# A change to a kernel

A Trainium2 kernel in raw Bass. Each change is traced through the code before it is run; then its result is given, and at the end why.

## The inputs

From the reference program:

~~~python
kernel_name = 'mk_macaron_d2_jaxref_r8_9ac717'
~~~

The reference program's inputs, by name, type and shape:

~~~text
L0_attn_x: float32 [1, 2048, 128]
L0_attn_Wq: float32 [128, 128]
L0_attn_bq: float32 [128]
L0_attn_Wk: float32 [128, 128]
L0_attn_bk: float32 [128]
L0_attn_Wv: float32 [128, 128]
L0_attn_bv: float32 [128]
L0_attn_Wo: float32 [128, 128]
L0_attn_bo: float32 [128]
L0_attn_qk_scale: float32 [1, 1, 1, 1]
L0_ffn_gate_W: float32 [8, 128]
L0_ffn_expert_W: float32 [8, 128, 128]
L0_ffn_out_W: float32 [128, 128]
L1_attn_Wqkv: float32 [384, 128]
L1_attn_bqkv: float32 [384]
L1_attn_Wout: float32 [128, 128]
L1_attn_bout: float32 [128]
L1_ffn_group_centroids: float32 [8, 128]
L1_ffn_expert_centroids: float32 [32, 128]
L1_ffn_bias: float32 [32]
L1_ffn_wg: float32 [32, 128, 256]
L1_ffn_wu: float32 [32, 128, 256]
L1_ffn_wd: float32 [32, 256, 128]
L1_ffn_sg: float32 [128, 256]
L1_ffn_su: float32 [128, 256]
L1_ffn_sd: float32 [256, 128]
~~~

## The kernel

This version passes the check below. Parts that the changes do not touch are left out, as marked.

~~~python
from contextlib import ExitStack
from collections import namedtuple
import numpy as np
import concourse.bass as bass
from concourse import mybir
F32 = mybir.dt.float32
BF16 = mybir.dt.bfloat16
I32 = mybir.dt.int32
U32 = mybir.dt.uint32
ALU = mybir.AluOpType
ACT = mybir.ActivationFunctionType
AX = mybir.AxisListType
P = 128
NTOK = 2048
NT = NTOK // P
CH = 512
NCH = NTOK // CH
TPC = CH // P
LN_EPS = 1e-5
E0 = 8
TOP_P = 0.3
NH = 16
HD = P // NH
QUADS = NH // 4
ITERS = QUADS * NCH
VW = HD + 1
PRING = 8
ACC, SIDE = 6, 7
PERIOD = QUADS * NT
RSLOT = 3
STEPS = 2 * NT
ZW = 1088
NORM_EPS = 1e-6
RUNS_K = ((0, 3), (0, 2), (0, 1))
RUNS_Q = ((0, 3), (1, 3), (2, 3))
SHIFT_ROW = 6 * HD
Q_ROWS = SHIFT_ROW + 2
BOUND_MAX = 40.0
MAX_STEPS = ITERS * 4 * TPC
NE = 32
NG = 8
TOPG = NG // 2
TOPK = 4
HID = 256
CAP = int(NTOK / NE * TOPK * 1.25)
RT = (CAP + P - 1) // P
BUF = RT * P
ROWS = NE * BUF
TAIL = CAP - (RT - 1) * P
RING = 4
GT = 2
NORMS = (0, 1, 4)
FAR = float(2 * ROWS)
PW = P + 2 * TOPK
C_ID, C_G, C_U, C_ONE, C_SUM, C_SPREAD = 0, 128, 256, 384, 512, 544
C_I8 = C_SPREAD + NCH * P
C_I32 = C_I8 + NG
C_BASE = C_I32 + NE
C_RES = C_BASE + NE
C_DEST = C_RES + NT
C_ROW = C_DEST + NT * TOPK
C_END = C_ROW + RT
S_PERM, S_ROT, S_PAD = 0, 128, 256
S_END = S_PAD + QUADS * P
def row_of(h, d):
    return 4 * HD * (h // 4) + 4 * d + h % 4
# ... lines 67 to 97 left out
def build(nc, a, consts_d, setup_d, cos_d, sin_d, out, stages=6):
    ctx = ExitStack()
    assert stages > 0
    with ctx:
        def sb(name, shape, dt=F32):
            return ctx.enter_context(nc.sbuf_tensor(name, shape, dt))
        def sem(name):
            return ctx.enter_context(nc.semaphore(name))
        def sems(prefix, names):
            return namedtuple(prefix, names)(*[sem(f"{prefix}_{n}") for n in names.split()])
        X = sb("X", [P, NT, P])
        XNT = sb("XNT", [P, NTOK])
        Kt = sb("Kt", [P, NH // 2, NTOK], BF16)
        Qt = sb("Qt", [P, ITERS, 2, CH], BF16)
        Z = sb("Z", [P, ZW])
        RA = sb("RA", [P, 8192])
        RB = sb("RB", [P, 8192])
        V = sb("V", [P, NT, P])
        raw0 = V[:, NT - 10:NT - 8, :]
        raw = V[:, NT - 8:NT, :]
        CST = sb("CST", [P, C_END])
# ... lines 119 to 137 left out
        PS = ctx.enter_context(nc.psum_tensor("PS", [P, 8, CH], F32))
        RA16 = RA[:, :].bitcast(BF16)
        KP = RA16[:, 0:3 * NTOK].rearrange("p (s n) -> p s n", s=3)
        QP = RA16[:, 3 * NTOK:6 * NTOK].rearrange("p (s n) -> p s n", s=3)
        SHB = RA16[:, 6 * NTOK:7 * NTOK]
        MX = RA[:, 0:MAX_STEPS]
        MXT = RA16[:, 2 * MAX_STEPS:3 * MAX_STEPS].rearrange("p (a n) -> p a n", a=2)
        o = 3 * NTOK // 2
        COS, SIN = RA[:, o:o + NTOK], RA[:, o + NTOK:o + 2 * NTOK]
        AT = RA[:, 2 * NTOK:3 * NTOK].rearrange("p (q n) -> p q n", q=QUADS)
        wq_, wk_, t1_, t2_ = (RB[:, i * NTOK:(i + 1) * NTOK] for i in range(4))
        PR = RB[:, :].rearrange("p (s n) -> p s n", s=PRING)
        VQ = sb("VQ", [P, NT, NH, VW])
        WRING = sb("WRING", [P, RING, HID * 3])
        ws = sb("ws", [P, 2, HID])
        wsd = sb("wsd", [P, 2, P])
        ROOT = sb("ROOT", [P, 3, TPC])
        FF = sb("FF", [P, 3, TPC * E0])
        XNA = RB[:, 3 * NTOK:4 * NTOK].rearrange("p (t d) -> p t d", t=NT)
        RS = sb("RS", [P, CH])
        XNW = RA[:, 0:NT * PW].rearrange("p (t d) -> p t d", t=NT)
        XN = XNW[:, :, 0:P]
        GB = RB[:, :].rearrange("p (j d) -> p j d", j=NT * TOPK)
        o = NT * PW
        OH = RA[:, o:o + TOPK * TPC * NE]
# ... lines 163 to 165 left out
        XNC = RA[:, o:o + CH].rearrange("p (t d) -> p t d", t=TPC)
        assert o + CH <= 2 * NTOK
        SH = RA[:, 2 * NTOK:4 * NTOK].rearrange("p (k n) -> p k n", k=2)
        WR = V[:, :, :].rearrange("p a b -> p (a b)")
        o = 0
        XET = RB[:, o:o + 2 * CAP].rearrange("p (b n) -> p b n", b=2)
        o += 2 * CAP
        XE = RB[:, o:o + RING * RT * PW].rearrange("p (r c d) -> p r c d", r=RING, c=RT)
        o += RING * RT * PW
        HT = RB[:, o:o + 4 * CAP].rearrange("p (b k n) -> p b k n", b=2, k=2)
        o += 4 * CAP
        SIL = RB[:, o:o + 2 * CAP].rearrange("p (k n) -> p k n", k=2)
        o += 2 * CAP
        OB = RB[:, o:o + 2 * BUF].rearrange("p (b c d) -> p b c d", b=2, c=RT)
        assert o + 2 * BUF <= 4 * NTOK
        S40 = WR[:, 0:NT * (NG + NE)].rearrange("p (t e) -> p t e", t=NT)
        MSK = WR[:, 640:1152]
        POS = WR[:, 1152:1664]
        ESC = WR[:, 1664:1664 + P].rearrange("p (t g) -> p t g", t=NT)
# ... lines 185 to 194 left out
        UNUSED = WR[:, 1792:1792 + NE * RT]
        HITS = WR[:, 1888:1888 + NE * RT]
        HIT = sb("HIT", [P, RT, TOPK])
        DST = sb("DST", [P, 2, RT])
        DI = sb("DI", [P, 2, RT], U32)
        XD = nc.dram_tensor("expert_rows", (ROWS, PW), F32, kind="Internal").ap()
        YD = nc.dram_tensor("weighted_terms", (NTOK * TOPK, P), F32, kind="Internal").ap()
        ident = CST[:, C_ID:C_ID + P]
        CS = RB[:, 0:S_END]
        G = CST[:, C_G:C_G + P]
# ... lines 205 to 215 left out
        SET = sems("setup", "mm1 cp1 mm2 cp2 centroid_roots squares unit_centroids centroids_turned zero ones onesrow fill")
        NS = sems("n", "var std normalised in_psum turned")
        FS = sems("f", "gates shifted exps products banks_free")
        DS = sems("d", "out_projected normed in_psum turned logits members counted slots")
        SF = sems("sf", "normed in_psum turned")
        HS = sems("sh", "hidden silu down added")
        AS = {i: sems(f"a{i}", "projected squared banks_free squares head_sums roots spread unit high "
# ... lines 223 to 225 left out
        MS = {i: sems(f"m{i}", "rows_taken summed "
# ... lines 227 to 230 left out
        SK = sem("sk")
        SQ = [sem(f"sq{b}") for b in range(2)]
        LQ = [sem(f"lq{q}") for q in range(QUADS)]
        LX = [sem(f"lx{r}") for r in range(RING)]
        LW = [sem(f"lw{r}") for r in range(RING)]
        SO = [sem(f"so{b}") for b in range(2)]
        GA = [sem(f"ga{g}") for g in range(NT // GT)]
# ... lines 238 to 265 left out
        FIRST_IN = 16 * len(first_loads)
        ALL_IN = 16 * len(loads)
        KD = nc.dram_tensor("k_parts", (QUADS, SHIFT_ROW, 4, NTOK), BF16, kind="Internal").ap()
        QD = nc.dram_tensor("q_parts", (QUADS, Q_ROWS, 4, NTOK), BF16, kind="Internal").ap()
        MD = nc.dram_tensor("maxima", (MAX_STEPS, P), BF16, kind="Internal").ap()
        def attention_loads(eng, s, k_done, before):
            def write(q, parts, dram, runs, done):
                row = 0
                for lo, hi in runs:
                    n = hi - lo
                    eng.dma_start(dram[q, row:row + HD * n].rearrange("(s d) j n -> (d j) s n", s=n),
                                  parts[32 * q:32 * q + 32, lo:hi, :]).then_inc(done, 16)
                    row += HD * n
            def write_q(q):
                write(q, QP, QD, RUNS_Q, SQ[q % 2])
                eng.dma_start(QD[q, SHIFT_ROW], SHB[32 * q:32 * q + 4, :]).then_inc(SQ[q % 2], 16)
            def read_k(q):
                for j in range(4):
                    r0 = 64 * (j % 2)
                    eng.dma_start(Kt[r0:r0 + SHIFT_ROW, 2 * q + j // 2, :], KD[q, :, j, :]).then_inc(LQ[q], 16)
            def read_q(q):
                eng.wait_ge(SQ[q % 2], 64 * (q // 2 + 1) + 128 * before)
                for j in range(4):
                    r0 = 64 * (j % 2)
                    eng.dma_start(Qt[r0:r0 + Q_ROWS, NCH * q:NCH * q + NCH, j // 2, :],
                                  QD[q, :, j, :].rearrange("r (c n) -> r c n", c=NCH)).then_inc(LQ[q], 16)
# ... lines 292 to 306 left out
        QUAD_LOADED = 16 * 4 * 2
        def bound_is_large(eng, s):
            eng.wait_ge(s.flag, 2)
            return eng.value_load(flag[0:1, 0:1], min_val=0, max_val=1) > 0
        def maximum_loads(eng, s):
            with eng.If(bound_is_large(eng, s)):
                eng.wait_ge(s.maxima, MAX_STEPS + 3)
                eng.dma_start(MD.rearrange("(a r) p -> r a p", a=2), MXT).then_inc(s.maxima_in_qt, 16)
                eng.wait_ge(s.maxima_in_qt, 16)
                rows = MD.rearrange("(q c j t) p -> q j c (t p)", q=QUADS, c=NCH, j=4)
                for q in range(QUADS):
                    for j in range(4):
                        r = 64 * (j % 2) + SHIFT_ROW + 1
                        eng.dma_start(Qt[r:r + 1, NCH * q:NCH * q + NCH, j // 2, :], rows[q, j].unsqueeze(0)).then_inc(s.maxima_in_qt, 16)
                eng.wait_ge(s.maxima_in_qt, 16 * (1 + NH))
        @block.sync
        def _(sp):
            def routed_dmas(i):
# ... lines 325 to 329 left out
                def load_weights(e, r):
                    one = bass.ds(e, 1)
                    sp.dma_start(WRING[:, r, 0:HID], a["L1_ffn_wg"][one].rearrange("e d h -> d (e h)")).then_inc(LW[r], 16)
                    sp.dma_start(WRING[:, r, HID:2 * HID], a["L1_ffn_wu"][one].rearrange("e d h -> d (e h)")).then_inc(LW[r], 16)
                    sp.dma_start(WRING[:, r, 2 * HID:3 * HID].rearrange("p (k d) -> p k d", k=2),
                                 a["L1_ffn_wd"][one].rearrange("e (k p) d -> p (e k) d", p=P)).then_inc(LW[r], 16)
                def load_rows(e, r):
                    sp.dma_start(XE[:, r, :, :], XD[bass.ds(e * BUF, BUF)].rearrange("(c p) d -> p c d", p=P)
                                 ).then_inc(LX[r], 16)
                for r in range(RING):
                    load_weights(r, r)
                turns = 1 if i == 3 else 2
                sp.wait_ge(AS[i - 2 if i == 3 else i - 1].out_ready, ITERS)
                sp.wait_ge(s.scattered, 16 * NT * TOPK)
                for r in range(RING):
# ... lines 345 to 383 left out
            for i in range(stages):
                if i in AS:
                    attention_loads(sp, AS[i], *((1, 1) if i == 4 else (2, 0)))
                    maximum_loads(sp, AS[i])
                if i in MS:
                    routed_dmas(i)
# ... lines 390 to 397 left out
        def _(pool):
            nc.gpsimd.memset(Z[:, :], 0.0).then_inc(SET.zero, 1)
            nc.gpsimd.memset(SHB, 1.0).then_inc(SET.ones, 1)
            for i in range(stages):
                if i not in MS:
                    continue
                s = MS[i]
                if i == 3:
                    pool.wait_ge(SET.fill, 32)
                for j in range(NT * TOPK):
                    if j % (TPC * TOPK) == 0:
                        pool.wait_ge(DS.slots, j // (TPC * TOPK) + (1 if i == 3 else NCH + 1))
                    nc.gpsimd.indirect_dma_start(XD, bass.IndirectOffsetOnAxis(srow[:, j:j + 1], 0), XNW[:, j // TOPK, :],
                                                 None, bounds_check=ROWS - 1, oob_is_err=False).then_inc(s.scattered, 16)
                with pool.Fori(0, NE // 2) as u:
                    for b in range(2):
                        pool.wait_ge(s.destinations, 2 * u + (b + 1))
                        pool.wait_ge(s.results, 2 * u + (b + 1))
                        pool.sem_inc(s.go, 1)
                        for c in range(RT):
                            n_ = P if c < RT - 1 else TAIL
# ... lines 419 to 422 left out
        def _(dve):
            count = [0]
            def link(ins):
                count[0] += 1
                ins.then_inc(dch, 1)
                dve.wait_ge(dch, count[0])
# ... lines 429 to 457 left out
            def inverse_root(y, v):
                h, w = ROOT[:, 0, :].bitcast(I32), ROOT[:, 1, :]
                link(nc.vector.tensor_scalar(h, v.bitcast(I32), 1, None, ALU.logical_shift_right))
                link(nc.vector.tensor_scalar(y.bitcast(I32), h, -1.0, 1597463007.0, ALU.mult, ALU.add))
                for _ in range(3):
                    link(nc.vector.tensor_tensor(w, y, y, ALU.mult))
                    link(nc.vector.scalar_tensor_tensor(out=w, in0=w, scalar=-0.5, in1=v, op0=ALU.mult, op1=ALU.mult))
                    link(nc.vector.scalar_tensor_tensor(out=y, in0=w, scalar=1.5, in1=y, op0=ALU.add, op1=ALU.mult))
            def chunk_norm(c, dst, done):
                ts_ = slice(TPC * c, TPC * c + TPC)
                for t in range(TPC * c, TPC * c + TPC):
                    last = nc.vector.bn_stats(st[:, t, :], X[:, t, :])
                link(last)
                for t in range(TPC * c, TPC * c + TPC):
                    last = nc.vector.bn_aggr(mv[:, t, :], st[:, t, :])
                link(last)
                link(nc.vector.tensor_scalar(sm[:, 0, ts_], mv[:, ts_, 1], LN_EPS, None, ALU.add))
                inverse_root(sm[:, 2, ts_], sm[:, 0, ts_])
                for t in range(TPC):
                    tt = TPC * c + t
                    last = nc.vector.tensor_scalar(dst[:, t, :], X[:, tt, :], mv[:, tt, 0:1], sm[:, 2, tt:tt + 1],
                                                   ALU.subtract, ALU.mult)
                last.then_inc(done, 1)
            def ffn0(i):
# ... lines 482 to 488 left out
                nc.vector.tensor_tensor(ge, lg, sm[:, 3, :].unsqueeze(2).to_broadcast([P, NT, E0]),
                                        ALU.subtract).then_inc(s.shifted, 1)
                dve.wait_ge(s.exps, done + 1)
                link(nc.vector.tensor_reduce(sm[:, 4, :], pp, AX.X, ALU.add))
                link(nc.vector.reciprocal(sm[:, 5, :], sm[:, 4, :]))
# ... lines 494 to 514 left out
            def set_flag(s, a, b):
                nc.vector.tensor_tensor(km[:, 7:8], a, b, ALU.mult).then_inc(s.flag, 1)
                dve.wait_ge(s.flag_row, 1)
                link(nc.vector.tensor_reduce(km[0:1, 6:7], PS[0:1, 0, 0:P], AX.X, ALU.max))
                nc.vector.tensor_scalar(flag[:, :], km[0:1, 6:7], BOUND_MAX ** 2, None, ALU.is_gt).then_inc(s.flag, 1)
# ... lines 520 to 532 left out
            def attention(i):
# ... lines 534 to 557 left out
                def inverse(n):
                    z = (t1_, t2_)[n]
                    dve.wait_ge(s.roots, n + 1)
                    link(nc.vector.tensor_scalar(z[:, 0:CH], z[:, 0:CH], NORM_EPS, None, ALU.add))
                    nc.vector.reciprocal(z[:, 0:CH], z[:, 0:CH]).then_inc(s.inverse, 1)
                def unit(n):
                    w = wk_ if n < NCH else wq_
                    cs = slice(n % NCH * CH, n % NCH * CH + CH)
                    dve.wait_ge(s.spread, n + 1)
                    if n < NCH:
                        nc.vector.tensor_tensor(w[:, cs], w[:, cs], PS[:, NCH + n, :], ALU.mult).then_inc(s.unit, 1)
                    else:
                        nc.vector.scalar_tensor_tensor(out=w[:, cs], in0=w[:, cs], scalar=bcol[:, 6:7],
                                                       in1=PS[:, n - NCH, :], op0=ALU.mult, op1=ALU.mult).then_inc(s.unit, 1)
# ... lines 572 to 585 left out
                KC, QC = range(NCH), range(NCH, 2 * NCH)
# ... lines 587 to 630 left out
                for written in SQ:
                    dve.wait_ge(written, 64 * QUADS // 2 * (2 if rope else 1))
                exact_maximum(s)
                oc = s.out_steps
                def evict(it):
                    at = AT[:, it % QUADS, :]
                    dve.wait_ge(s.out_ready, it + 1)
                    nc.vector.tensor_copy(at, PS[:, ACC, :]).then_inc(s.acc_free, 1)
                    dve.wait_ge(s.acc_free, it + 2)
                    nc.vector.stream_shuffle(RS[:, :], at, [HD] * 32).then_inc(oc, 1)
                    dve.wait_ge(oc, it * 3 + 1)
                    nc.vector.reciprocal(RS[:, :], RS[:, :]).then_inc(oc, 1)
                    dve.wait_ge(oc, it * 3 + 2)
                    nc.vector.tensor_tensor(at, at, RS[:, :], ALU.mult).then_inc(oc, 1)
                for it in range(ITERS):
                    evict(it)
                    c, q = it // QUADS - 1, it % QUADS
                    if it == QUADS - 1:
                        route_setup()
                    if it % QUADS == QUADS - 1:
                        after_attention(i, it // QUADS)
                        if rope:
                            before_routing(i, it // QUADS)
                    elif c >= 0 and q == 0:
                        if rope:
                            turn_and_route(i, c)
                        else:
                            second_ffn(i, c)
                            before_routing(i, c)
                    elif c >= 0 and q == 1 and not rope:
                        turn_and_route(i, c)
                if not rope:
                    second_ffn(i, NCH - 1)
                    before_routing(i, NCH - 1)
                turn_and_route(i, NCH - 1)
            def route_setup():
                nc.vector.tensor_copy(XNW[:, :, P + TOPK:PW], CST[:, C_DEST:C_DEST + NT * TOPK].rearrange("p (t k) -> p t k", t=NT))
            def after_attention(i, c):
                done = NCH if i == 4 else 0
                xc = X[:, TPC * c:TPC * c + TPC, :]
                dve.wait_ge(DS.out_projected, done + c + 1)
                link(nc.vector.tensor_tensor(xc, xc, PS[:, SIDE, :].rearrange("p (t d) -> p t d", t=TPC), ALU.add))
                if i == 1:
                    chunk_norm(c, XNC, SF.normed)
            def second_ffn(i, c):
                ts_ = slice(TPC * c, TPC * c + TPC)
                dve.wait_ge(SF.in_psum, c + 1)
                nc.vector.tensor_copy(XNT[:, c * CH:c * CH + CH], PS[:, SIDE, :]).then_inc(SF.turned, 1)
                lg = PS[:, SIDE, 0:TPC * E0].rearrange("p (t e) -> p t e", e=E0)
                ge, pp, ov = (FF[:, k, :].rearrange("p (t e) -> p t e", e=E0) for k in range(3))
                shape = [P, TPC, E0]
                dve.wait_ge(FS.gates, c + 2)
                link(nc.vector.tensor_reduce(sm[:, 3, ts_], lg, AX.X, ALU.max))
                nc.vector.tensor_tensor(ge, lg, sm[:, 3, ts_].unsqueeze(2).to_broadcast(shape), ALU.subtract).then_inc(FS.shifted, 1)
                dve.wait_ge(FS.exps, c + 2)
                link(nc.vector.tensor_reduce(sm[:, 4, ts_], pp, AX.X, ALU.add))
                link(nc.vector.reciprocal(sm[:, 5, ts_], sm[:, 4, ts_]))
                link(nc.vector.tensor_tensor(ge, pp, sm[:, 5, ts_].unsqueeze(2).to_broadcast(shape), ALU.mult))
                link(nc.vector.tensor_scalar(ov, ge, TOP_P, None, ALU.is_gt))
                link(nc.vector.tensor_reduce(sm[:, 6, ts_], ov, AX.X, ALU.add))
                nc.vector.tensor_scalar(sm[:, 7, ts_], sm[:, 6, ts_], -0.5, 0.5 * E0, ALU.mult, ALU.add)
                link(nc.vector.scalar_tensor_tensor(out=sm[:, 4, ts_], in0=sm[:, 6, ts_], scalar=0.5,
                                                    in1=ge[:, :, 1], op0=ALU.mult, op1=ALU.mult))
                link(nc.vector.tensor_tensor(sm[:, 3, ts_], sm[:, 7, ts_], ge[:, :, 0], ALU.mult))
                for r in range(2):
                    dve.wait_ge(FS.products, NT // 2 + 2 * c + r + 1)
                    for e in range(2):
                        for k in range(2):
                            t = TPC * c + 2 * r + k
                            last = nc.vector.scalar_tensor_tensor(
                                out=X[:, t, :], in0=PS[:, SIDE, 2 * P * k + P * e:2 * P * k + P * e + P],
                                scalar=sm[:, 3 + e, t:t + 1], in1=X[:, t, :], op0=ALU.mult, op1=ALU.add)
                        if e == 0:
                            link(last)
                    last.then_inc(FS.banks_free, 1)
                dve.wait_ge(FS.banks_free, NT // 2 + 2 * c + 2)
            def before_routing(i, c):
                ts_ = slice(TPC * c, TPC * c + TPC)
                chunk_norm(c, XN[:, ts_, :], DS.normed)
                link(nc.vector.scalar_tensor_tensor(out=sm[:, 3, ts_], in0=mv[:, ts_, 1], scalar=float(P), in1=sm[:, 2, ts_],
                                                    op0=ALU.mult, op1=ALU.mult))
                link(nc.vector.tensor_tensor(sm[:, 5, ts_], sm[:, 3, ts_], sm[:, 2, ts_], ALU.mult))
                inverse_root(sm[:, 6, ts_], sm[:, 5, ts_])
                link(nc.vector.tensor_scalar(sm[:, 6, ts_], sm[:, 6, ts_], 1e12, None, ALU.min))
            def turn_and_route(i, c):
                done = NCH if i == 4 else 0
                dve.wait_ge(DS.in_psum, done + c + 1)
                nc.vector.tensor_copy(XNT[:, c * CH:c * CH + CH], PS[:, SIDE, :]).then_inc(DS.turned, 1)
                route(i, c)
            W = NG + NE
            HN = TPC
            iota8 = CST[:, C_I8:C_I8 + NG]
            iota32 = CST[:, C_I32:C_I32 + NE]
            cnt = [UNUSED[:, NE * k:NE * k + NE] for k in range(2)]
            def route(i, c):
                done = NCH if i == 4 else 0
                ts_ = slice(HN * c, HN * c + HN)
                part = slice(HN * NE * c, HN * NE * (c + 1))
                sc, tp, ix, ixf, gm = S40[:, ts_, :], top8[:, ts_, :], idx8[:, ts_, :], idxf[:, ts_, :], gmk[:, ts_, :]
                def top(values):
                    for t in range(HN):
                        last = nc.vector.max(tp[:, t, :], values[:, t, :])
                    link(last)
                    for t in range(HN):
                        last = nc.vector.max_index(ix[:, t, :], tp[:, t, :], values[:, t, :])
                    link(last)
                    link(nc.vector.tensor_copy(ixf, ix))
                def one_hot(dst, width, iota):
                    shape = [P, HN, TOPK, width]
                    link(nc.vector.tensor_tensor(dst, iota.unsqueeze(1).unsqueeze(1).to_broadcast(shape),
                                                 ixf[:, :, 0:TOPK].unsqueeze(3).to_broadcast(shape), ALU.is_equal))
                dve.wait_ge(DS.logits, done + c + 1)
                link(nc.vector.tensor_tensor(sc, PS[:, SIDE, 0:HN * W].rearrange("p (t e) -> p t e", t=HN),
                                             sm[:, 6, ts_].unsqueeze(2).to_broadcast([P, HN, W]), ALU.mult))
                top(sc[:, :, 0:NG])
                ohg = OH2[:, 0:HN * TOPG * NG].rearrange("p (t k g) -> p t k g", t=HN, k=TOPG)
                one_hot(ohg, NG, iota8)
                link(nc.vector.tensor_reduce(gm, ohg.rearrange("p t k g -> p t g k"), AX.X, ALU.add))
# ... lines 749 to 751 left out
                gb = [P, HN, NG, NE // NG]
                nc.vector.tensor_scalar(ESC[:, ts_, :], gm, -1.0, 1e9, ALU.add, ALU.mult)
                link(nc.vector.tensor_tensor(esg, esg, gm.unsqueeze(3).to_broadcast(gb), ALU.mult))
                link(nc.vector.tensor_tensor(esg, esg, ESC[:, ts_, :].unsqueeze(3).to_broadcast(gb), ALU.add))
                top(es)
                nc.vector.tensor_copy(XNW[:, ts_, P:P + TOPK], ixf[:, :, 0:TOPK])
                oh = OH.rearrange("p (t k e) -> p t k e", t=HN, k=TOPK)
                one_hot(oh, NE, iota32)
                with nc.allow_low_precision("zeros and ones"):
                    nc.vector.tensor_reduce(M16[:, part].rearrange("p (e t) -> p e t", e=NE), oh.rearrange("p t k e -> p e t k"),
                                            AX.X, ALU.add).then_inc(DS.members, 1)
                reset = OH2[:, 0:HN * NE]
                link(nc.vector.tensor_copy(reset.rearrange("p (e t) -> p e t", e=NE),
                                           CST[:, C_RES:C_RES + HN].unsqueeze(1).to_broadcast([P, NE, HN])))
                dve.wait_ge(DS.counted, done + c + 1)
                pos = POS[:, part]
                p3 = pos.rearrange("p (e t) -> p e t", e=NE)
# ... lines 769 to 786 left out
                link(nc.vector.tensor_reduce(slotf[:, tk].rearrange("p (t k) -> p t k", t=HN), oh2, AX.X, ALU.add))
                nc.vector.tensor_copy(srow[:, tk], slotf[:, tk]).then_inc(DS.slots, 1)
            def routed(i):
                s = MS[i]
                had = 0 if i == 3 else NCH
                dve.wait_ge(DS.slots, had + NCH)
                nc.vector.tensor_copy(cnt[0], cnt[1]).then_inc(s.rows_taken, 1)
                dve.wait_ge(s.rows_taken, 1)
# ... lines 795 to 800 left out
                nc.vector.tensor_tensor(g3, top8[:, :, 0:TOPK], top8[:, :, 0:1].to_broadcast([P, NT, TOPK]),
                                        ALU.subtract).then_inc(s.shifted, 1)
                dve.wait_ge(s.exps, 1)
                e3 = rtt[:, 3, 0:NT * TOPK]
                link(nc.vector.tensor_reduce(sm[:, 3, :], e3.rearrange("p (t k) -> p t k", t=NT), AX.X, ALU.add))
# ... lines 806 to 822 left out
                def take_rows(e, b):
                    dve.wait_ge(s.turned, e + 1)
                    nc.vector.tensor_copy(XET[:, b, :], PS[:, b, 0:CAP]).then_inc(s.rows_taken, 1)
                def destinations(e, r, first=False):
                    b = r % 2
                    if not first:
                        dve.wait_ge(SO[b], 16 * RT * (e // 2 + sent))
                    nc.vector.scalar_tensor_tensor(
                        out=HIT[:, :, :], in0=XE[:, r, :, P:P + TOPK], scalar=CST[:, bass.ds(C_I32 + e, 1)],
                        in1=XE[:, r, :, P + TOPK:PW], op0=ALU.is_equal, op1=ALU.mult).then_inc(s.dest_chain, 1)
                    dve.wait_ge(s.dest_chain, 2 * e + 1)
                    nc.vector.tensor_reduce(DST[:, b, :], HIT[:, :, :], AX.X, ALU.add).then_inc(s.dest_chain, 1)
                    dve.wait_ge(s.dest_chain, 2 * e + 2)
                    nc.vector.tensor_tensor(DI[:, b, :], DST[:, b, :], UNUSED[:, bass.ds(RT * e, RT)], ALU.add).then_inc(s.destinations, 1)
                sent = 0 if i == 3 else NE // 2
                def hidden(e, b, first=False):
                    for m in range(2):
                        dve.wait_ge(s.silu, e * 2 + (m + 1))
                        if not first and m == 0:
                            dve.wait_ge(s.down, e - 1)
                        nc.vector.tensor_tensor(HT[:, b, m, :], SIL[:, m, :], PS[:, 3 + 2 * m, 0:CAP],
                                                ALU.mult).then_inc(s.hidden, 1)
# ... lines 845 to 879 left out
        def _(act):
            def setup_ffn0():
                act.wait_ge(SET.mm1, 1)
                nc.scalar.copy(wt[:, 0, :], PS[:, 0, 0:P])
                nc.scalar.copy(wcat[:, 2 * P:2 * P + E0], PS[:, 0, P:P + E0]).then_inc(SET.cp1, 1)
                act.wait_ge(SET.mm2, 1)
                nc.scalar.copy(wcat[:, 0:2 * P], PS[:, 4, 0:2 * P]).then_inc(SET.cp2, 1)
            def setup_centroids():
                act.wait_ge(SET.squares, 1)
                nc.scalar.activation(cst1[:, 1:2], cst1[:, 0:1], ACT.Sqrt).then_inc(SET.centroid_roots, 1)
# ... lines 890 to 908 left out
            def deviations(i):
                if i:
                    nc.scalar.activation(km[:, 5:6], CST[:, C_ONE:C_ONE + 1], ACT.Sqrt)
                act.wait_ge(NS.var, NORMS.index(i) + 1)
                nc.scalar.activation(sm[:, 1, :], sm[:, 0, :], ACT.Sqrt).then_inc(NS.std, 1)
            def norm(i):
                s = NS
                if i:
                    deviations(i)
                for c in range(NCH):
                    act.wait_ge(s.in_psum, NCH * NORMS.index(i) + c + 1)
                    nc.scalar.copy(XNT[:, c * CH:c * CH + CH], PS[:, c, :]).then_inc(s.turned, 1)
            def ffn0(i):
                s, done = FS, 0
                act.wait_ge(s.shifted, done + 1)
                nc.scalar.activation(V[:, 1, :], V[:, 0, :], ACT.Exp).then_inc(s.exps, 1)
            def attention(i):
                s = AS[i]
                rope = i == 4
                def square(n):
                    z, w = (t1_, wk_) if n < NCH else (t2_, wq_)
                    cs = slice(n % NCH * CH, n % NCH * CH + CH)
                    act.wait_ge(s.squares, n + 1)
                    nc.scalar.activation(z[:, cs], w[:, cs], ACT.Square).then_inc(s.squared, 1)
                def high(n):
                    w, part = (wk_, KP[:, 0, :]) if n < NCH else (wq_, QP[:, 2, :])
                    cs = slice(n % NCH * CH, n % NCH * CH + CH)
                    if not rope:
                        act.wait_ge(s.unit, n + 1)
                    nc.scalar.copy(part[:, cs], w[:, cs]).then_inc(s.high, 1)
                def middle(n):
                    w, part = (wk_, KP[:, 1, :]) if n < NCH else (wq_, QP[:, 1, :])
                    cs = slice(n % NCH * CH, n % NCH * CH + CH)
                    act.wait_ge(s.rest, n + 1)
                    nc.scalar.copy(part[:, cs], w[:, cs]).then_inc(s.middle, 1)
                KC, QC = range(NCH), range(NCH, 2 * NCH)
                if rope:
                    for n in KC:
                        square(n)
# ... lines 948 to 955 left out
                    for c in range(NCH):
                        cs = slice(c * CH, c * CH + CH)
                        act.wait_ge(s.inverse, c + 1)
                        nc.scalar.activation(t1_[:, cs], t1_[:, cs], ACT.Sqrt).then_inc(s.roots, 1)
# ... lines 960 to 974 left out
                for n in range(ITERS * STEPS):
                    slot = 2 * (n % RSLOT)
                    act.wait_ge(s.scores, n + 1)
                    nc.scalar.activation(PR[:, n % PRING, :], PS[:, slot:slot + 2, :].rearrange("p a b -> p (a b)"),
                                         ACT.Exp).then_inc(s.exps, 1)
                    c, m = n // (2 * PERIOD) - 1, n % (2 * PERIOD) // 2
                    if not rope and c >= 0 and n % 2 and m == 24:
                        gate_exps(c)
                if not rope:
                    gate_exps(NCH - 1)
            def gate_exps(c):
                act.wait_ge(FS.shifted, c + 2)
                nc.scalar.activation(FF[:, 1, :], FF[:, 0, :], ACT.Exp).then_inc(FS.exps, 1)
            def routed(i):
                s = MS[i]
                act.wait_ge(s.shifted, 1)
                nc.scalar.activation(rtt[:, 3, 0:NT * TOPK], gate, ACT.Exp).then_inc(s.exps, 1)
                for st_ in range(2 * NCH):
                    c, m = st_ // 2, st_ % 2
                    act.wait_ge(s.gate_up, st_ + 1)
                    nc.scalar.activation(SH[:, m, c * CH:c * CH + CH], PS[:, 2 * m, :], ACT.Silu).then_inc(HS.silu, 1)
                def gates(e):
                    for m in range(2):
                        act.wait_ge(s.gate_up, e * 2 + (2 * NCH + m + 1))
                        nc.scalar.activation(SIL[:, m, :], PS[:, 2 + 2 * m, 0:CAP], ACT.Silu).then_inc(s.silu, 1)
                stored = 0 if i == 3 else NE // 2
                def take_out(e, b, again):
                    act.wait_ge(s.down, e + 1)
                    if again is not None:
                        act.wait_ge(SO[b], (again + stored) * (16 * RT))
                    nc.scalar.copy(OB[:, b, 0:RT - 1, :].rearrange("p c d -> p (c d)"), PS[:, 6 + b, 0:(RT - 1) * P])
                    nc.scalar.copy(OB[0:TAIL, b, RT - 1, :], PS[0:TAIL, 6 + b, (RT - 1) * P:RT * P]).then_inc(s.results, 1)
# ... lines 1007 to 1035 left out
        def _(pe):
            def setup_ffn0():
                pe.wait_ge(s_first, FIRST_IN)
                nc.tensor.transpose(PS[:, 0, 0:P], raw[:, 2, :], ident)
                nc.tensor.transpose(PS[:, 0, P:P + E0], cen2[0:E0, :], ident[0:E0, 0:E0]).then_inc(SET.mm1, 1)
                pe.wait_ge(SET.cp1, 1)
                for e in range(2):
                    last = nc.tensor.matmul(PS[:, 4, P * e:P * e + P], raw[:, e, :], wt[:, 0, :], start=True, stop=True)
                last.then_inc(SET.mm2, 1)
                pe.wait_ge(SET.cp2, 1)
# ... lines 1046 to 1063 left out
            def norm(i, XNi):
                s = NS
                k = NORMS.index(i)
                for t in range(NT):
                    pe.wait_ge(s.normalised, NT * k + t + 1)
                    last = nc.tensor.transpose(PS[:, t // TPC, P * (t % TPC):P * (t % TPC) + P], XNi[:, t, :], ident)
                    if t % TPC == TPC - 1:
                        last.then_inc(s.in_psum, 1)
# ... lines 1072 to 1087 left out
            def attention(i):
# ... lines 1089 to 1140 left out
                def scores(n):
                    it, kt, p = n // STEPS, n % STEPS // 2, n % 2
                    c, q = it // QUADS, it % QUADS
                    if c == 0 and kt == 0 and p == 0:
                        pe.wait_ge(LQ[q], loaded)
                    for side in range(2):
                        r0 = 64 * side
                        last = nc.tensor.matmul(PS[:, 2 * (n % RSLOT) + side, :],
                                                Kt[r0:r0 + Q_ROWS, 2 * q + p, P * kt:P * kt + P],
                                                Qt[r0:r0 + Q_ROWS, NCH * q + c, p, :], start=True, stop=True)
                    last.then_inc(s.scores, 1)
                def weigh(m):
                    it, kt = m // NT, m % NT
                    if kt == 0:
                        pe.wait_ge(s.acc_free, it + 1)
                    for j in range(4):
                        last = nc.tensor.matmul(PS[32 * j:32 * j + VW, ACC, :], VQ[:, kt, 4 * (it % QUADS) + j, :],
                                                PR[:, (2 * m + j // 2) % PRING, CH * (j % 2):CH * (j % 2) + CH],
                                                start=(kt == 0), stop=(kt == NT - 1), tile_position=(0, 32 * j))
                    if kt == NT - 1:
                        last.then_inc(s.out_ready, 1)
                d = DS
                done = NCH if rope else 0
                def out_projection(c, t):
                    if t == 0:
                        pe.wait_ge(s.out_steps, 3 * QUADS * (c + 1))
                        if c:
                            pe.wait_ge(d.slots, done + c)
                    for q in range(QUADS):
                        last = nc.tensor.matmul(PS[:, SIDE, P * t:P * t + P], AT[:, q, P * t:P * t + P],
                                                wo[:, 1 if rope else 0, q, :], start=(q == 0), stop=(q == QUADS - 1))
                    if t == TPC - 1:
                        last.then_inc(d.out_projected, 1)
                def ffn_turn(c):
                    pe.wait_ge(SF.normed, c + 1)
                    for t in range(TPC):
                        last = nc.tensor.transpose(PS[:, SIDE, P * t:P * t + P], XNC[:, t, :], ident)
                    last.then_inc(SF.in_psum, 1)
                def ffn_gates(c):
                    pe.wait_ge(SF.turned, c + 1)
                    for t in range(TPC):
                        last = nc.tensor.matmul(PS[:, SIDE, E0 * t:E0 * t + E0], XNT[:, c * CH + P * t:c * CH + P * t + P],
                                                wcat[:, 2 * P:], start=True, stop=True)
                    last.then_inc(FS.gates, 1)
                def ffn_products(c, half):
                    if half == 0:
                        pe.wait_ge(FS.shifted, c + 2)
                    else:
                        pe.wait_ge(FS.banks_free, NT // 2 + 2 * c + 1)
                    for k in range(2):
                        t = 2 * half + k
                        last = nc.tensor.matmul(PS[:, SIDE, 2 * P * k:2 * P * k + 2 * P],
                                                XNT[:, c * CH + P * t:c * CH + P * t + P], wcat[:, 0:2 * P],
                                                start=True, stop=True)
                    last.then_inc(FS.products, 1)
                def turn(c):
                    pe.wait_ge(d.normed, done + c + 1)
                    for t in range(TPC):
                        last = nc.tensor.transpose(PS[:, SIDE, P * t:P * t + P], XN[:, TPC * c + t, :], ident)
                    last.then_inc(d.in_psum, 1)
                def logits(c):
                    pe.wait_ge(d.turned, done + c + 1)
                    for t in range(TPC):
                        last = nc.tensor.matmul(PS[:, SIDE, (NG + NE) * t:(NG + NE) * t + NG + NE],
                                                XNT[:, c * CH + P * t:c * CH + P * t + P], r40[:, :], start=True, stop=True)
                    last.then_inc(d.logits, 1)
                def counts(c):
                    pe.wait_ge(d.members, done + c + 1)
                    n_ = NE * TPC
                    nc.tensor.matmul(PS[:, SIDE, 0:n_], U16[:, 0, :], M16[:, n_ * c:n_ * c + n_], start=True, stop=True)
                    nc.tensor.matmul(PS[:, SIDE, n_:2 * n_], U16[:, 1, :], M16[:, n_ * c:n_ * c + n_],
                                     start=True, stop=True).then_inc(d.counted, 1)
                def beside(c, k):
                    if k in (6, 8, 10, 12):
                        out_projection(c, (k - 6) // 2)
                    if rope:
                        if k == 18:
                            turn(c)
                        elif k == 24:
                            logits(c)
                        elif k == 30:
                            counts(c)
                    else:
                        if k == 17:
                            ffn_turn(c)
                        elif k == 22:
                            ffn_gates(c)
                        elif k in (25, 28):
                            ffn_products(c, (k - 25) // 3)
                        elif k == 34:
                            turn(c)
                        elif k == 39:
                            logits(c)
                        elif k == 45:
                            counts(c)
                with pe.If(bound_is_large(pe, s)):
                    pe.wait_ge(s.v_ready, NCH)
                    for l in LQ:
                        pe.wait_ge(l, loaded)
                    for u in range(ITERS):
# ... lines 1241 to 1259 left out
                for m in range(ITERS * NT):
                    n = 2 * m + RSLOT
                    pe.wait_ge(s.exps, 2 * m + 1)
                    if n < ITERS * STEPS:
                        scores(n)
                    if m:
                        weigh(m - 1)
                    if m >= PERIOD:
                        beside(m // PERIOD - 1, m % PERIOD)
                    pe.wait_ge(s.exps, 2 * m + 2)
                    if n + 1 < ITERS * STEPS:
                        scores(n + 1)
                weigh(ITERS * NT - 1)
                for k in range(PERIOD):
                    beside(NCH - 1, k)
            def routed(i):
# ... lines 1276 to 1299 left out
                before = 0 if i == 3 else NE // RING
                def turn(u, r, first):
                    b = r % 2
                    pe.wait_ge(LX[r], (u + before) * 16 + 16)
                    if not first:
                        pe.wait_ge(s.rows_taken, u * RING + r)
                    for c in range(RT):
                        n_ = P if c < RT - 1 else TAIL
                        last = nc.tensor.transpose(PS[:, b, P * c:P * c + n_], XE[0:n_, r, c, 0:P], ident[0:n_, 0:n_])
                    last.then_inc(s.turned, 1)
                def up(e, u, r, first=False):
                    b = r % 2
                    pe.wait_ge(s.rows_taken, e + 2)
                    pe.wait_ge(LW[r], (u + before) * 48 + 48)
                    for m in range(2):
                        if not first:
                            pe.wait_ge(s.hidden, e * 2 + (m - 1))
                        for k in range(2):
                            last = nc.tensor.matmul(PS[:, 2 + 2 * m + k, 0:CAP], WRING[:, r, HID * k + P * m:HID * k + P * m + P],
                                                    XET[:, b, :], start=True, stop=True)
                        last.then_inc(s.gate_up, 1)
                def down(e, r, first=False):
                    b = r % 2
                    pe.wait_ge(s.hidden, e * 2 + 2)
                    if not first:
                        pe.wait_ge(s.results, e - 1)
                    for c in range(RT):
                        n_ = P if c < RT - 1 else TAIL
                        for m in range(2):
                            last = nc.tensor.matmul(PS[0:n_, 6 + b, P * c:P * c + P], HT[:, b, m, P * c:P * c + n_],
                                                    WRING[:, r, 2 * HID + P * m:2 * HID + P * m + P],
                                                    start=(m == 0), stop=(m == 1))
                    last.then_inc(s.down, 1)
# ... lines 1333 to 1356 left out
_INS = ['L0_attn_x', 'L0_attn_Wq', 'L0_attn_bq', 'L0_attn_Wk', 'L0_attn_bk', 'L0_attn_Wv', 'L0_attn_bv', 'L0_attn_Wo',
# ... lines 1358 to 1360 left out
def kernel(**inputs):
    import concourse.bacc as bacc
    from concourse.bass_utils import run_bass_kernel_spmd
    nc = bacc.Bacc("TRN2", target_bir_lowering=False, num_devices=1)
    arrays = {f"in_{n}_dram": np.ascontiguousarray(inputs[n]) for n in _INS}
    arrays.update(zip(("consts_dram", "setup_dram", "cos_dram", "sin_dram"), constants()))
    aps = {n: nc.dram_tensor(n, v.shape, mybir.dt.from_np(v.dtype), kind="ExternalInput").ap()
           for n, v in arrays.items()}
    out = nc.dram_tensor("out_dram", (1, NTOK, P), F32, kind="ExternalOutput").ap()
    build(nc, {n: aps[f"in_{n}_dram"] for n in _INS}, aps["consts_dram"], aps["setup_dram"], aps["cos_dram"], aps["sin_dram"], out)
    r = run_bass_kernel_spmd(nc, [arrays], core_ids=[0])
    return r.results[0]["out_dram"]
~~~

## The check

Each version is built for the chip and then run in the instruction-level simulator with its race detector on. The run must end, and the outputs must be finite and agree with the reference within bounds. A version can fail by a data race, a semaphore race, a deadlock, NaN or inf, wrong values, a read of memory that it has not written, or a refusal by the build. The simulator fills memory that was never written with NaN and refuses most reads of bytes that still belong to an earlier tile.

## Change 1, to the kernel above

~~~diff
--- before.py
+++ after.py
@@ -29,6 +29,7 @@
 PERIOD = QUADS * NT
 RSLOT = 3
 STEPS = 2 * NT
+FIRST_SCATTER_FFN, FIRST_SCATTER, SCATTER_EVERY = 47, 33, 3
 ZW = 1088
 NORM_EPS = 1e-6
 RUNS_K = ((0, 3), (0, 2), (0, 1))
@@ -404,9 +405,14 @@
                 s = MS[i]
                 if i == 3:
                     pool.wait_ge(SET.fill, 32)
+                first = {3: FIRST_SCATTER_FFN, 5: FIRST_SCATTER}[i]
                 for j in range(NT * TOPK):
-                    if j % (TPC * TOPK) == 0:
-                        pool.wait_ge(DS.slots, j // (TPC * TOPK) + (1 if i == 3 else NCH + 1))
+                    c, n = j // (TPC * TOPK), j % (TPC * TOPK)
+                    if n == 0:
+                        pool.wait_ge(DS.slots, c + (1 if i == 3 else NCH + 1))
+                    if c < NCH - 1:
+                        pool.wait_ge(AS[1 if i == 3 else 4].exps,
+                                     2 * (PERIOD * (c + 1) + first + n * (SCATTER_EVERY if c < NCH - 2 else 1)))
                     nc.gpsimd.indirect_dma_start(XD, bass.IndirectOffsetOnAxis(srow[:, j:j + 1], 0), XNW[:, j // TOPK, :],
                                                  None, bounds_check=ROWS - 1, oob_is_err=False).then_inc(s.scattered, 16)
                 with pool.Fori(0, NE // 2) as u:
@@ -647,22 +653,27 @@
                     c, q = it // QUADS - 1, it % QUADS
                     if it == QUADS - 1:
                         route_setup()
-                    if it % QUADS == QUADS - 1:
-                        after_attention(i, it // QUADS)
+                    if q == QUADS - 1:
+                        after_attention(i, c + 1)
                         if rope:
-                            before_routing(i, it // QUADS)
+                            before_routing(c + 1)
+                            take_turned(i, c + 1)
+                        else:
+                            take_ffn_turned(c + 1)
                     elif c >= 0 and q == 0:
                         if rope:
-                            turn_and_route(i, c)
+                            route(i, c)
                         else:
-                            second_ffn(i, c)
-                            before_routing(i, c)
+                            second_ffn(c)
+                            before_routing(c)
+                            take_turned(i, c)
                     elif c >= 0 and q == 1 and not rope:
-                        turn_and_route(i, c)
+                        route(i, c)
                 if not rope:
-                    second_ffn(i, NCH - 1)
-                    before_routing(i, NCH - 1)
-                turn_and_route(i, NCH - 1)
+                    second_ffn(NCH - 1)
+                    before_routing(NCH - 1)
+                    take_turned(i, NCH - 1)
+                route(i, NCH - 1)
             def route_setup():
                 nc.vector.tensor_copy(XNW[:, :, P + TOPK:PW], CST[:, C_DEST:C_DEST + NT * TOPK].rearrange("p (t k) -> p t k", t=NT))
             def after_attention(i, c):
@@ -672,10 +683,11 @@
                 link(nc.vector.tensor_tensor(xc, xc, PS[:, SIDE, :].rearrange("p (t d) -> p t d", t=TPC), ALU.add))
                 if i == 1:
                     chunk_norm(c, XNC, SF.normed)
-            def second_ffn(i, c):
-                ts_ = slice(TPC * c, TPC * c + TPC)
+            def take_ffn_turned(c):
                 dve.wait_ge(SF.in_psum, c + 1)
                 nc.vector.tensor_copy(XNT[:, c * CH:c * CH + CH], PS[:, SIDE, :]).then_inc(SF.turned, 1)
+            def second_ffn(c):
+                ts_ = slice(TPC * c, TPC * c + TPC)
                 lg = PS[:, SIDE, 0:TPC * E0].rearrange("p (t e) -> p t e", e=E0)
                 ge, pp, ov = (FF[:, k, :].rearrange("p (t e) -> p t e", e=E0) for k in range(3))
                 shape = [P, TPC, E0]
@@ -704,19 +716,19 @@
                             link(last)
                     last.then_inc(FS.banks_free, 1)
                 dve.wait_ge(FS.banks_free, NT // 2 + 2 * c + 2)
-            def before_routing(i, c):
+            def before_routing(c):
+                chunk_norm(c, XN[:, TPC * c:TPC * c + TPC, :], DS.normed)
+            def token_lengths(c):
                 ts_ = slice(TPC * c, TPC * c + TPC)
-                chunk_norm(c, XN[:, ts_, :], DS.normed)
                 link(nc.vector.scalar_tensor_tensor(out=sm[:, 3, ts_], in0=mv[:, ts_, 1], scalar=float(P), in1=sm[:, 2, ts_],
                                                     op0=ALU.mult, op1=ALU.mult))
                 link(nc.vector.tensor_tensor(sm[:, 5, ts_], sm[:, 3, ts_], sm[:, 2, ts_], ALU.mult))
                 inverse_root(sm[:, 6, ts_], sm[:, 5, ts_])
                 link(nc.vector.tensor_scalar(sm[:, 6, ts_], sm[:, 6, ts_], 1e12, None, ALU.min))
-            def turn_and_route(i, c):
+            def take_turned(i, c):
                 done = NCH if i == 4 else 0
                 dve.wait_ge(DS.in_psum, done + c + 1)
                 nc.vector.tensor_copy(XNT[:, c * CH:c * CH + CH], PS[:, SIDE, :]).then_inc(DS.turned, 1)
-                route(i, c)
             W = NG + NE
             HN = TPC
             iota8 = CST[:, C_I8:C_I8 + NG]
@@ -739,6 +751,7 @@
                     shape = [P, HN, TOPK, width]
                     link(nc.vector.tensor_tensor(dst, iota.unsqueeze(1).unsqueeze(1).to_broadcast(shape),
                                                  ixf[:, :, 0:TOPK].unsqueeze(3).to_broadcast(shape), ALU.is_equal))
+                token_lengths(c)
                 dve.wait_ge(DS.logits, done + c + 1)
                 link(nc.vector.tensor_tensor(sc, PS[:, SIDE, 0:HN * W].rearrange("p (t e) -> p t e", t=HN),
                                              sm[:, 6, ts_].unsqueeze(2).to_broadcast([P, HN, W]), ALU.mult))
@@ -978,7 +991,7 @@
                     nc.scalar.activation(PR[:, n % PRING, :], PS[:, slot:slot + 2, :].rearrange("p a b -> p (a b)"),
                                          ACT.Exp).then_inc(s.exps, 1)
                     c, m = n // (2 * PERIOD) - 1, n % (2 * PERIOD) // 2
-                    if not rope and c >= 0 and n % 2 and m == 24:
+                    if not rope and c >= 0 and n % 2 and m == 22:
                         gate_exps(c)
                 if not rope:
                     gate_exps(NCH - 1)
@@ -1211,27 +1224,27 @@
                     nc.tensor.matmul(PS[:, SIDE, n_:2 * n_], U16[:, 1, :], M16[:, n_ * c:n_ * c + n_],
                                      start=True, stop=True).then_inc(d.counted, 1)
                 def beside(c, k):
-                    if k in (6, 8, 10, 12):
-                        out_projection(c, (k - 6) // 2)
+                    if k in (5, 7, 9, 11):
+                        out_projection(c, (k - 5) // 2)
                     if rope:
-                        if k == 18:
+                        if k == 16:
                             turn(c)
-                        elif k == 24:
+                        elif k == 18:
                             logits(c)
-                        elif k == 30:
+                        elif k == 29:
                             counts(c)
                     else:
-                        if k == 17:
+                        if k == 16:
                             ffn_turn(c)
-                        elif k == 22:
+                        elif k == 18:
                             ffn_gates(c)
-                        elif k in (25, 28):
-                            ffn_products(c, (k - 25) // 3)
+                        elif k in (24, 26):
+                            ffn_products(c, (k - 24) // 2)
+                        elif k == 32:
+                            turn(c)
                         elif k == 34:
-                            turn(c)
-                        elif k == 39:
                             logits(c)
-                        elif k == 45:
+                        elif k == 44:
                             counts(c)
                 with pe.If(bound_is_large(pe, s)):
                     pe.wait_ge(s.v_ready, NCH)
~~~

### Trace

1. Hunks in order.
- Three constants are added: 47, 33, 3.
- Pool scatter loop: an added wait on `AS[1].exps` or `AS[4].exps` before each scatter of chunks 0 to 2.
- DVE attention loop: after `evict(it)` the work is split again. The copies of the turned rows (SIDE to XNT) move before the next evict, and `route` is called directly.
- `second_ffn` loses its first wait and copy to `take_ffn_turned`; `before_routing` loses the length arithmetic on `sm` rows 3, 5, 6.
- `route` gains `token_lengths(c)`.
- ACT: `gate_exps` moves from m == 24 to 22.
- PE `beside`: projection at k 5, 7, 9, 11; rope turn/logits/counts at 16/18/29; otherwise ffn turn 16, gates 18, products 24 and 26, turn 32, logits 34, counts 44.

2. Constants: NT = 16, QUADS = 4, NCH = 4, PERIOD = 64, ITERS = 16, STEPS = 32. The exps semaphore ends at 16*32 = 512.
Pool targets, i = 3: chunk 0 from 2*(64+47) = 222 to 2*(64+47+45) = 312; chunk 1 from 350 to 440; chunk 2, spacing 1, from 478 to 2*(192+47+15) = 508. Chunk 3 has no such wait.
For i = 5: chunk 1 ends at 2*(128+33+45) = 412, chunk 2 at 480. All are at most 512, so every wait is met if ACT runs. The dict keys 3 and 5 match the stages implied by `AS[i - 2 if i == 3 else i - 1]`; the MS line itself is partly left out.

3. Could ACT, DVE or PE need the Pool while it waits? In the printed attention code none waits on `scattered`; the sync engine does, only after `AS[...].out_ready` reaches ITERS. No cycle there.
Does the delay lose an order? `DS.slots` is still waited on at n == 0 of every chunk, before the first read of `srow` and `XNW`. The added wait is additional. Attention 4's reuse of RA comes after stage 3, whose row loads wait for `scattered` to reach `16 * NT * TOPK`. Closed.

4. Deadlock limit for the DVE. `weigh` at kt == 0 waits `s.acc_free, it + 1`. The copy in evict(it+1) is needed by weigh(16(it+3)-16), which PE issues at m = 16(it+2)+1, before `beside` of that m. So DVE work between evict(it) and evict(it+1) may depend on `beside` only up to m = 16(it+2).

5. Non-rope, chunk 0, after evict(3): limit m = 80. `after_attention` needs `out_projected` 1, from k = 11, m = 75. Projection at m = 69 waits `out_steps` 12, given by evict(3), whose out_ready came at m = 64.
Then `chunk_norm` posts SF.normed and `take_ffn_turned` waits SF.in_psum 1, posted by `ffn_turn` at k = 16, m = 80. That is exactly the limit. Does it hold? In m = 80, weigh(79) precedes beside; weigh(80), wanting acc_free 6, comes at m = 81. PE's ffn_turn waits SF.normed, which the DVE posts without needing anything past m = 75. It closes with no slack.

6. After evict(4): limit m = 96. Gates at m = 82 wait SF.turned 1, posted before evict(4). DVE then waits FS.gates 2, posts shifted 2. ACT calls gate_exps at n = 128+45 = 173; it needs shifted 2, which depends on m = 82 and evict(4) (m = 80). Scores 173 is issued at m = 85, so nothing PE needs before shifted is held back: m = 82 asks at most exps 166 against 174 already posted.
Products at m = 88 wait shifted; at m = 90 they wait banks_free 8+0+1. DVE then posts DS.normed and waits DS.in_psum from turn at k = 32, m = 96. Again exactly the limit, and weigh(96) is issued at m = 97 only. Closed.

7. After evict(5): limit m = 112. Logits at m = 98 wait DS.turned 1, posted before evict(5). Counts at m = 108 wait members, posted inside `route`. 108 is under 112. evict(6) and evict(7) follow with no other work between. The next projection, m = 133, waits slots 1 and out_steps 24. Middle chunk c = 1 shifts all by 64 and gives the same margins.

8. Rope: after evict(3), projection at 75, turn at 80 (limit 80), copy, then evict(4). Logits at 82 wait DS.turned 5. Route after evict(4) has limit 96; counts at k = 29 are m = 93. Closed.

9. Last chunk: at it = 15, c = 2, so the branch handles chunk 3. PE has issued weigh(255) and runs `beside(3, k)` for all k without weigh. Non-rope: take_ffn_turned(3) in the loop, then second_ffn, before_routing, take_turned, route; ACT ends with gate_exps(3). Rope: take_turned(3) in the loop, then route(3) once. Every chunk gets each call exactly once: at it = 3 the value c = -1 makes c + 1 = 0, and `c >= 0` keeps later branches off for it = 4 to 15 only as intended.

10. SIDE bank conflicts. The Trainium skill says two engines on one bank and quadrant at once is an error. Sequence: projection writes, DVE add reads and is linked before SF.normed; ffn_turn writes, copy reads and posts SF.turned; gates write, reduce and subtract read and post shifted; products write, DVE reads, banks_free; half 1 likewise; then DS.normed after the banks_free wait; turn, copy, DS.turned; logits, linked multiply, members; counts, and the out_projection of the next chunk waits slots. Each next write waits on the preceding reader's completion, whatever k is. The final reads of counts are partly left out but unchanged.

11. XNT: take_turned overwrites the chunk that ffn_products read. DVE has waited FS.products for both halves before. XNC: chunk_norm(c+1) follows SF.in_psum c+1. AT: evict(4) writes AT row 0 only after after_attention waited out_projected. Closed.

12. token_lengths reads `mv` and `sm[:, 2]`, written in chunk_norm by linked instructions. The skill says DVE program order alone does not make a read-after-write safe; `link` waits give it. Does anything overwrite them between? Non-rope passes `take_turned`, which writes XNT, and for chunks 0 to 2 evict(4c+5); rope passes `take_turned` and for chunks 0 to 2 evict(4c+4); evict touches AT and RS. The next chunk uses another `ts_`.
`sm[:, 3]` was read as product scalar; banks_free closed that. `sm[:, 6]` ends with a link before the multiply on the logits, and the call stands ahead of it in `route`.

13. Names: second_ffn(c), before_routing(c) and the new functions match their printed calls; `ts_` is defined in token_lengths and second_ffn. XN slice `TPC * c:TPC * c + TPC` is the old one. FF row 1: gate_exps(c+1) waits shifted c+3, after DVE finished chunk c. Operand kinds are unchanged.

14. Forecast: no fault is found. The riskiest places are the two waits that sit exactly on the limit, ffn turn at m = 80 and turn at m = 96; both close because `weigh(m - 1)` with kt == 0 comes one trip later. The riskiest moved read is `sm[:, 2]` in token_lengths, closed by the links in inverse_root. A pass is expected.

Verdict before the run: it passes the check (chance of passing: 90 in 100).

### Result

The version passed the check. It also gave the right result on a Trainium2 chip.

## Why change 1 passed

A near version deadlocked:

~~~text
DeadlockException: Deadlock detected!
simulate(): machine quiescent with 64 timeline(s) still parked — deadlock:
  core 0 I-13529: parked on SemWait { wait: SyncWait { sync_type: semaphore, id: 194, ant_name: Some("a4_acc_free"), wait_mode: sem_ge_imm, wait_value: Some(6), wait_reg: None }, receive_overhead_ns: 29 }
  core 0 I-3324: parked on SemWait { wait: SyncWait { sync_type: semaphore, id: 132, ant_name: Some("d_in_psum"), wait_mode: sem_ge_imm, wait_value: Some(5), wait_reg: None }, receive_overhead_ns: 7 }
[cut]
~~~

From that version to this one (the hunks that bear on the fault; 7 others are left out):

~~~diff
--- before.py
+++ after.py
@@ -1226,9 +1228,9 @@
                         out_projection(c, (k - 5) // 2)
                     if rope:
-                        if k == 18:
+                        if k == 16:
                             turn(c)
-                        elif k == 20:
+                        elif k == 18:
                             logits(c)
-                        elif k == 28:
+                        elif k == 29:
                             counts(c)
                     else:
~~~

One of the places without slack, and the one where the near version stopped, is the rope branch after `evict(3)`. The DVE now runs `take_turned(i, c + 1)` there, so it waits `DS.in_psum` 5 before `evict(4)`. Only `turn(0)` on the PE posts that value, and only `evict(4)` brings `acc_free` to 6.

`weigh(80)` has it = 5 and kt = 0, so it waits `s.acc_free` 6. It is issued as `weigh(m - 1)` at m = 81. The line `if k == 16:` puts `turn(0)` in `beside` at m = 64 + 16 = 80, one trip earlier, so the cycle never closes.

The near version had `if k == 18:`, which is m = 82. The PE then stood at `weigh(80)` before reaching `turn(0)`, while the DVE stood before `evict(4)`. The message shows both waits: `a4_acc_free` at 6 and `d_in_psum` at 5. That they are the PE and the DVE is likely, since the message names no engine.

The rule comes from the code: each engine's wait holds back its own later instructions, so work between two evictions may depend on the PE only up to m = 16(it+2). The moved `token_lengths`, the scatter constants and the counts positions do not enter this cycle.

The trace in hindsight. The forecast was right. Steps 4 and 8 decided it: limit m = 80 after `evict(3)`, rope turn at 64 + 16 = 80. Step 5 gives the same bound for the other branch, and step 6 gives 96 for its turn. Those counts recompute correctly.

Step 9 is false in "`c >= 0` keeps later branches off for it = 4 to 15": c is 0 to 2 there, so the test admits them, and it blocks only it = 0 to 3. Nothing rested on it.

Step 14 names the zero-slack waits as "ffn turn at m = 80 and turn at m = 96" and leaves out the rope turn, which the near run shows to be fatal when late. Step 10 met left-out `route` lines. The pass settles the deadlock doubt of steps 4 to 9 for the printed schedule.

To carry over. When a wait moves ahead of the eviction that frees an accumulator, compute the trip at which the producing engine itself waits for that eviction, and check that the awaited instruction is issued before it in every branch.
